# A change to a kernel

A Trainium2 kernel in raw Bass. Each change is traced through the code before it is run; then its result is given, and at the end why.

## The inputs

From the reference program:

~~~python
kernel_name = 'mk_decoder_postln_d2_seqx_r4_792e1f'
~~~

The reference program's inputs, by name, type and shape:

~~~text
x: float32 [8, 256, 256]
ctx_768: float32 [8, 256, 192]
L0_attn_W_qkv: float32 [256, 768]
L0_attn_b_qkv: float32 [768]
L0_attn_W_vconv: float32 [256, 3]
L0_xattn_Wv: float32 [128, 256]
L0_xattn_bv: float32 [128]
L0_xattn_Wt: float32 [128, 192]
L0_xattn_bt: float32 [128]
L0_ffn_w1_w: float32 [1024, 256]
L0_ffn_w1_s: float32 [1024]
L0_ffn_w2_w: float32 [1024, 256]
L0_ffn_w2_s: float32 [1024]
L0_ffn_h1_w: float32 [1024, 1024]
L0_ffn_h1_s: float32 [1024]
L0_ffn_h2_w: float32 [1024, 1024]
L0_ffn_h2_s: float32 [1024]
L0_ffn_w3_w: float32 [256, 1024]
L0_ffn_w3_s: float32 [256]
L1_attn_Wqkv: float32 [768, 256]
L1_attn_bqkv: float32 [768]
L1_attn_Wout: float32 [256, 256]
L1_attn_bout: float32 [256]
L1_attn_proj: float32 [16, 16, 64]
L1_xattn_Wq: float32 [256, 256]
L1_xattn_bq: float32 [256]
L1_xattn_Wk: float32 [192, 256]
L1_xattn_bk: float32 [256]
L1_xattn_Wv: float32 [192, 256]
L1_xattn_bv: float32 [256]
L1_xattn_Wo: float32 [256, 256]
L1_xattn_bo: float32 [256]
L1_ffn_gate_w: float32 [256, 8]
L1_ffn_w1: float32 [8, 256, 1024]
L1_ffn_b1: float32 [8, 1024]
L1_ffn_w2: float32 [8, 1024, 256]
L1_ffn_b2: float32 [8, 256]
~~~

## The kernel

This version passes the check below. Parts that the changes do not touch are left out, as marked.

~~~python
from contextlib import ExitStack
import numpy as np
import concourse.bass as bass
from concourse import mybir
F32 = mybir.dt.float32
F32R = mybir.dt.float32r
U32 = mybir.dt.uint32
ALU = mybir.AluOpType
ACT = mybir.ActivationFunctionType
AX = mybir.AxisListType
P = 128
B, S, D = 8, 256, 256
DC = 192
TT = S // P
NT = B * TT
KC = D // P
CK = DC // 2
HID = 1024
FC = HID // P
NH, DH, M = 16, 16, 64
NE = 8
SB = 512
# ... lines 23 to 28 left out
VW = 34
VH = 3
NVT = -(-NH // VH)
CW = 1024
TOPK = 2
BT = 256
XPB = B * S // BT
NBK = (TOPK * B * S - NE) // BT + NE
NONE = 1 << 20
class Engine:
    def __init__(self, sem):
        self.sem, self.count, self.queue = sem, 0, []
    def do(self, instruction, after=(), signal=None):
        if signal is None:
            self.count += 1
            signal = (self.sem, 1, self.count)
        self.queue.append((list(after), instruction, signal))
        return (signal[0], signal[2])
    def quiet(self, instruction, after=()):
        self.queue.append((list(after), instruction, None))
    def last(self):
        return (self.sem, self.count)
    def play(self, eng):
        seen = {}
        for after, instruction, signal in self.queue:
            for sem, value in after:
                if value > seen.get(id(sem), 0):
                    eng.wait_ge(sem, value)
# ... lines 57 to 60 left out
class Turns:
    def __init__(self, buffers, after=()):
        self.free = [(b, list(after)) for b in buffers]
    def take(self):
        return self.free.pop(0)
    def give(self, buffer, readers):
        self.free.append((buffer, list(readers)))
def build(nc, a, out):
# ... lines 69 to 72 left out
    with ctx:
        def sem(name):
            return ctx.enter_context(nc.semaphore(name))
        def sb(name, shape, dt=F32, scope=ctx, side="left"):
            return scope.enter_context(nc.sbuf_tensor(name, shape, dt, side=side))
# ... lines 78 to 80 left out
        banks = Turns([ctx.enter_context(nc.psum_tensor(f"bank{i}", [P, 512], F32)) for i in range(8)])
        loads = {}
        def load(name, dst, src, after=()):
            if name not in loads:
                loads[name] = [sem(f"l_{name}"), 0]
            loads[name][1] += 16
# ... lines 87 to 104 stand in the diff
                n = src.shape[0]
                fn = lambda e, dst=dst, src=src, n=n: e.transpose(dst, src, ident[0:n, 0:n])
                if i < len(parts) - 1:
                    pe.quiet(fn, after if i == 0 else ())
                else:
                    tok = pe.do(fn, after if i == 0 else ())
            return tok
        def act_do(o, i, func, after=(), **kw):
            return act.do(lambda e: e.activation(o, i, func, **kw), after)
        def tt(eng, o, x, y, op, after=()):
            return eng.do(lambda e: e.tensor_tensor(o, x, y, op), after)
        def ts(eng, o, x, s1, s2, op0, op1=None, after=()):
            if op1 is None:
                return eng.do(lambda e: e.tensor_scalar(o, x, s1, s2, op0), after)
            return eng.do(lambda e: e.tensor_scalar(o, x, s1, s2, op0, op1), after)
        def stt(o, x, s, y, op0, op1, after=(), **kw):
            return dve.do(lambda e: e.scalar_tensor_tensor(out=o, in0=x, scalar=s, in1=y, op0=op0, op1=op1, **kw),
                          after)
        def copy(eng, o, i, after=()):
            return eng.do(lambda e: e.tensor_copy(o, i), after)
        def f(ap):
            return ap.bitcast(F32)
# ... lines 127 to 140 left out
        def split_pool(hi, lo, x, after):
            t_hi = ts(pool, hi, x, 1.0, 0.0, ALU.mult, ALU.add, after=after)
            t_lo = tt(pool, lo, x, f(hi), ALU.subtract, [t_hi])
            return [t_hi, t_lo]
        def fence():
            return [x.last() for x in (pe, act, dve, pool)]
        x_tok = sb("x_tok", [P, NT, D])
        ident = sb("ident", [P, P])
        ones = sb("ones", [P, P])
        ln_stats = sb("ln_stats", [P, 2, TT, 6])
        ln_mv = sb("ln_mv", [P, 2, TT, 2])
        ln_rstd = sb("ln_rstd", [P, 2, TT])
# ... lines 153 to 157 left out
        before = sb("before", [P, P])
# ... lines 159 to 168 left out
        ctx_t = Turns([[sb(f"ctx_{n}{i}", [CK, 2, S], F32R, mid) for n in ("hi", "lo")] for i in range(2)])
        x_rows = nc.dram_tensor("x_rows", (B * S, D), F32, kind="Internal").ap()
        y_rows = nc.dram_tensor("y_rows", (TOPK * B * S, D), F32, kind="Internal").ap()
# ... lines 172 to 179 left out
            return buf[:, c, b * S:(b + 1) * S]
        def xt_tile(b, t):
            c0 = b * S + t * P
            return [(xt_hi[:, c, c0:c0 + P], xt_lo[:, c, c0:c0 + P]) for c in range(KC)]
# ... lines 184 to 205 stand in the diff
            t_tr = transposes(bank, [(bank[:, c * S + t * P:c * S + (t + 1) * P],
                                      x_tok[:, b * TT + t, c * P:(c + 1) * P])
                                     for c in range(KC) for t in range(TT)], [t_x, t_const, *free])
            hi = xt_hi[:, :, b * S:(b + 1) * S]
            lo = xt_lo[:, :, b * S:(b + 1) * S]
            done = split_bank(hi, lo, bank[:, :].rearrange("p (c t) -> p c t", c=KC), [t_tr, *xt_readers])
# ... lines 212 to 214 left out
        def weights(split, hi, lo, source, after=()):
# ... lines 216 to 223 left out
        def at(round_, gen):
            plan.append((round_, len(plan), gen))
# ... lines 226 to 237 left out
        wqkv = [sb(f"wqkv_{n}", [P, KC, 3 * D], F32R, early) for n in ("hi", "lo")]
# ... lines 239 to 261 left out
        qa = [[sb(f"qa_{n}{i}", [P, KC, S], F32R, early) for n in ("hi", "lo")] for i in range(2)]
        ka = [[sb(f"ka_{n}{i}", [P, KC, S], F32R, early) for n in ("hi", "lo")] for i in range(2)]
# ... lines 264 to 267 left out
        ctok_t = Turns([[sb(f"ctok_{n}{i}", [P, TT, D], F32R, early) for n in ("hi", "lo")] for i in range(2)])
        sm_t = Turns([sb(f"scoreA{i}", [P, 3 * P], F32, early) for i in range(2)])
        pa_t = Turns([sb(f"probA{i}", [P, 3 * P], F32, early) for i in range(2)])
        pta_t = Turns([[sb(f"probTA_{n}{i}", [P, 3 * P], F32R, early) for n in ("hi", "lo")] for i in range(2)])
# ... lines 272 to 381 left out
        wv_b = [sb(f"bwv_{n}", [P, KC, P], F32R, early) for n in ("hi", "lo")]
        wt_b = [sb(f"bwt_{n}", [CK, 2, P], F32R, early) for n in ("hi", "lo")]
# ... lines 384 to 400 left out
        vt_t = Turns([[sb(f"vt_{n}{i}", [P, 2, S], F32R, early) for n in ("hi", "lo")] for i in range(4)])
# ... lines 402 to 479 left out
        wraw_t = Turns([(i, sb(f"wraw{i}", [P, CW], F32, late, "right")) for i in range(3)], t_early)
        wpiece_t = Turns([[sb(f"wpiece_{n}{i}", [P, CW], F32R, late, "right") for n in ("hi", "lo")] for i in range(3)], t_early)
        hid = [[sb(f"hid{i}_{n}", [P, FC, SB], F32R, late, "right") for n in ("hi", "lo")] for i in range(2)]
        hf_t = Turns([sb(f"hf{i}", [P, SB], F32, late, "right") for i in range(2)], t_early)
        sg_t = Turns([sb(f"sg{i}", [P, SB], F32, late, "right") for i in range(2)], t_early)
# ... lines 485 to 495 left out
        def ffn():
# ... lines 497 to 504 left out
            for s in range(NSB):
# ... lines 506 to 568 left out
                for bi, b in enumerate(seqs):
# ... lines 570 to 582 left out
                    for t in range(TT):
                        t_y = tt(dve, r[:, t, :], bank[:, t * D:(t + 1) * D], s3b[:, :], ALU.mult,
                                 [t_mm, *t_scl, *r_free])
                    banks.give(bank, [t_y])
                    t_r = tt(dve, r[:, :, :], r[:, :, :], x_tok[:, b * TT:(b + 1) * TT, :], ALU.add,
                             [t_y, *x_ready[b]])
                    yield from layernorm(b, r, [t_r], [t_mm])
                for (wh, wl), _ in halves:
                    wpiece_t.give((wh, wl), [t_mm])
                hid_readers[0] = [t_mm]
        at(0, ffn())
        run()
        late.close()
# ... lines 596 to 627 stand in the diff
            for i, bank in enumerate(accs):
                t_e = act_do(acc_sb[:, 2 * i:2 * i + 2, :], bank[:, :].rearrange("p (j s) -> p j s", j=2),
                             ACT.Identity, [t_acc, *s_free])
                banks.give(bank, [t_e])
                toks.append(t_e)
# ... lines 633 to 663 stand in the diff
                                     for c in range(KC) for t in range(TT)], [t_ct, *free])
            ctok2_t.give(ctok, [t_tr])
            (ch, cl), ct_free = cT_t.take()
            t_cs = split_bank(ch[:, :, :], cl[:, :, :], bank[:, :].rearrange("p (c s) -> p c s", c=KC),
                              [t_tr, *ct_free])
# ... lines 669 to 671 left out
            for t in range(TT):
                t_y = product(bank[:, t * D:(t + 1) * D],
# ... lines 674 to 689 left out
        sbd = lambda name, shape, dt=F32: sb(name, shape, dt, dpart, "right")
# ... lines 691 to 707 left out
        state_d = {}
        def prelude_d(b):
            ((qh, ql), (kh, kl)), qk_free = qk_t.take()
            need = [*xt_ready[b], *t_dw, *t_db]
            toks = []
            for which, (hi, lo) in enumerate(((qh, ql), (kh, kl))):
                bank, free = banks.take()
                for c in range(KC):
                    col = (which * KC + c) * P
                    t_mm = product(bank[:, c * S:(c + 1) * S],
                                   [((dw[0][:, k, col:col + P], dw[1][:, k, col:col + P]),
                                     (xt(xt_hi, b, k), xt(xt_lo, b, k))) for k in range(KC)], [*need, *free])
                reads = split_biased([(hi[:, c, :], lo[:, c, :], bank[:, c * S:(c + 1) * S],
                                       dbias[:, which * KC + c:which * KC + c + 1]) for c in range(KC)],
# ... lines 722 to 728 stand in the diff
                               [(sh, (dw[0][:, k, 2 * D:3 * D], dw[1][:, k, 2 * D:3 * D]))
                                for k, sh in enumerate(xt_tile(b, t))], free)
            vf, vf_free = vf_t.take()
            for t in range(TT):
                t_vf = tt(dve, vf[:, t, :], bank[:, t * D:(t + 1) * D], dbv[:, :], ALU.add, [t_mm, *vf_free, *t_late])
            banks.give(bank, [t_vf])
            xb, xb_free = xb_t.take()
# ... lines 736 to 750 stand in the diff
            pair_bufs, f_free = feat_t.take()
            feat_hi, feat_lo = pair_bufs
            (qfh, kfh), (qfl, kfl) = ((x[:, 0, :], x[:, 1, :]) for x in pair_bufs)
            bank, free = banks.take()
            for w, (hi, lo) in enumerate((st["q"], st["k"])):
                t_f = product(bank[:, w * S:(w + 1) * S],
                              [((proj[0][:, j, :], proj[1][:, j, :]), (hi[:, c, :], lo[:, c, :]))],
                              [*st["qk_ready"], *t_dp, *free])
# ... lines 759 to 761 left out
            t_hi = act_do(feat_hi[:, :, :], both, ACT.Relu, [t_f, *f_free])
# ... lines 763 to 782 left out
            for g, ((ah, al), awm, t_h) in enumerate(aws):
                t_l = tt(dve, al[:, :], awm[:, :], f(ah[:, :]), ALU.subtract, [t_h])
                awm_t.give(awm, [t_h, t_l])
                aws[g] = ((ah, al), [t_h, t_l])
            yield
            if j == 0:
                st["accs"] = [banks.take() for _ in range(3)]
            for g in range(2):
                h = 2 * j + g
                (ah, al), ready = aws[g]
# ... lines 793 to 800 stand in the diff
            first_of_tile = h % VH == 0
            last_of_tile = h % VH == VH - 1 or h == NH - 1
            terms = [(t, w, cols) for t, hi, lo, cols in parts for w in (lo, hi)]
# ... lines 804 to 827 stand in the diff
        epart = ExitStack()
        sbe = lambda name, shape, dt=F32: sb(name, shape, dt, epart, "right")
        NS4 = 4
# ... lines 831 to 851 left out
        scale_e = float(DH) ** -0.5
        state_e = {}
        def prelude_e(b):
# ... lines 855 to 859 left out
            for half in range(2):
# ... lines 861 to 868 left out
                for j in range(2):
                    n = 2 * half + j
                    t_m = act_do(qm[:, j, :], bank[:, j * S:(j + 1) * S], ACT.Identity, [t_mm, *t_eb, *m_free],
                                 scale=low_rows[:, 0:1], bias=ebias[:, 2 * NS4 + n:2 * NS4 + n + 1])
                for j in range(2):
                    n = 2 * half + j
                    t_q = stt(qs[:, n, :], bank[:, j * S:(j + 1) * S], ebias[:, n:n + 1], f(qm[:, j, :]),
                              ALU.add, ALU.subtract, [t_m, *q_free])
                toks = [t_m, t_q]
# ... lines 878 to 885 stand in the diff
                    n = 2 * half + j
                    t_mm = product(bank[:, j * S:(j + 1) * S],
                                   [((ek[0][:, k, n * P:(n + 1) * P], ek[1][:, k, n * P:(n + 1) * P]),
                                     (cxh[:, k, :], cxl[:, k, :])) for k in range(2)], [*t_cx, *free])
                toks = split_biased([(kh[:, n, :], kl[:, n, :], bank[:, (n % 2) * S:(n % 2 + 1) * S],
                                      ebias[:, NS4 + n:NS4 + n + 1]) for n in (2 * half, 2 * half + 1)],
# ... lines 892 to 898 stand in the diff
                               [((cxh[:, k, t * P:(t + 1) * P], cxl[:, k, t * P:(t + 1) * P]),
                                 (ev[0][:, k, :], ev[1][:, k, :])) for k in range(2)], free)
            ctx_t.give((cxh, cxl), [t_mm])
            vf, vf_free = vf_t.take()
            for t in range(TT):
                t_vf = tt(dve, vf[:, t, :], bank[:, t * D:(t + 1) * D], ebv[:, :], ALU.add, [t_mm, *t_eb, *vf_free])
            banks.give(bank, [t_vf])
            xb, xb_free = xb_t.take()
# ... lines 907 to 913 stand in the diff
            qs, (kh, kl) = st["q"], st["k"]
            bank, free = banks.take()
            for t in range(TT):
                o = bank[:, t * S:(t + 1) * S]
                q = qs[rows, n, t * P:(t + 1) * P]
                t_s = matmuls([(o, q, kl[rows, n, :]), (o, q, kh[rows, n, :])], [*st["qk_ready"], *free])
            if h == NH - 1:
                qs_t.give(qs, [t_s])
                ks_t.give((kh, kl), [t_s])
            sc, sc_free = se_t.take()
            small, sm_free = sme_t.take()
# ... lines 925 to 939 stand in the diff
            bank, free = banks.take()
            t_t = transposes(bank, [(bank[:, kt * S + t * P:kt * S + (t + 1) * P], pr[:, t, kt * P:(kt + 1) * P])
                                    for kt in range(TT) for t in range(TT)], [t_p, *free])
            pe_t.give(pr, [t_t])
            (ph, pl), pt_free = pte_t.take()
            both = bank[:, :].rearrange("p (k s) -> p k s", k=TT)
            t_hi = act_do(ph[:, :, :], both, ACT.Identity, [t_t, *pt_free])
            yield
            ready = [t_hi, tt(dve, pl[:, :, :], both, f(ph[:, :, :]), ALU.subtract, [t_hi])]
            banks.give(bank, ready)
            yield
            if h == 0:
# ... lines 952 to 959 stand in the diff
        ridx_t = Turns([(sbe(f"ridx{i}", [P, TT, NE], U32), sbe(f"slot{i}", [P, TT, TOPK], U32)) for i in range(2)],
                       t_d)
        t_seen = [t_rt[-1]]
        t_codes, t_rows = [], []
        def route(b):
            t_store = sp.do(lambda e: e.dma_start(
                x_rows[b * S:(b + 1) * S, :].rearrange("(t p) d -> p t d", p=P), x_tok[:, b * TT:(b + 1) * TT, :]),
# ... lines 967 to 969 left out
            t_x = tt(pool, xtf[:, :, :], f(xt_hi[:, :, b * S:(b + 1) * S]), f(xt_lo[:, :, b * S:(b + 1) * S]), ALU.add,
# ... lines 971 to 1048 left out
            xs = x_tok[:, b * TT:(b + 1) * TT, :]
            t_a = tt(dve, xs, bank[:, :].rearrange("p (t d) -> p t d", t=TT), xs, ALU.add,
                     [t_b, t_store, *x_ready[b], *xt_ready[b]])
            banks.give(bank, [t_a])
            x_ready[b] = [t_a]
        def finish_e(b):
# ... lines 1055 to 1066 stand in the diff
        mid.close()
        t_e = fence()
        fpart = ExitStack()
# ... lines 1070 to 1084 stand in the diff
        past = sbf("past", [P, NE])
        expert_of = sbf("expert_of", [P, NBK])
        row_stats = sbf("row_stats", [P, 4])
        row_i = sbf("row_i", [P, 1], U32)
        wrow_i = sbf("wrow_i", [P, NBK], U32)
        block_codes = sbf("block_codes", [NBK, BT], U32)
        block_codes_f = sbf("block_codes_f", [NBK, BT])
# ... lines 1092 to 1101 left out
        bank, free = banks.take()
# ... lines 1103 to 1110 left out
        t_p = ts(dve, past[:, :], ends[:, :], row_no[:, 0:1], None, ALU.is_le, after=[t_n])
        t_p = dve.do(lambda e: e.tensor_reduce(row_stats[:, 0:1], past[:, :], AX.X, ALU.add), [t_p])
        t_p = tt(dve, past[:, :], past[:, :], ends[:, :], ALU.mult, [t_p])
        t_p = dve.do(lambda e: e.tensor_reduce(row_stats[:, 1:2], past[:, :], AX.X, ALU.max), [t_p])
        t_p = stt(row_stats[:, 2:3], row_stats[:, 0:1], float(XPB), row_no[:, :], ALU.mult, ALU.add, [t_p])
        t_p = tt(dve, row_stats[:, 2:3], row_stats[:, 2:3], row_stats[:, 1:2], ALU.subtract, [t_p])
        t_p = ts(dve, row_i[:, :], row_stats[:, 2:3], float(NE * XPB), None, ALU.min, after=[t_p])
# ... lines 1118 to 1120 left out
        for i in range(1, NE - 1):
            t_w = stt(expert_of[:, :], block_no[:, :], ends[:, i:i + 1], expert_of[:, :], ALU.is_ge, ALU.add, [t_w])
        t_w = ts(dve, wrow_i[:, :], expert_of[:, :], float(P), row_no[:, 0:1], ALU.mult, ALU.add, after=[t_w])
        raws = {}
        def gather_weights(j):
            (i, raw1), free1 = w1r_t.take()
            (i2, raw2), free2 = w2r_t.take()
            t_1 = gather(f"w1raw{i}", raw1[:, :], a["F_w1"], wrow_i[:, j:j + 1], [t_w, *free1])
# ... lines 1129 to 1135 stand in the diff
                                for t in range(BR)], [t_c, *free])
        t_c = copy(dve, code_f[:, :], bank[:, 0:BR * NBK], [t_t])
        banks.give(bank, [t_c])
        t_slot = copy(dve, slot_i[:, :], code_f[:, :], [t_c])
        t_f = ts(dve, token_f[:, :], code_f[:, :], float(B * S), float(-B * S), ALU.is_ge, ALU.mult, after=[t_c])
        t_f = tt(dve, token_f[:, :], token_f[:, :], code_f[:, :], ALU.add, [t_f])
        t_tok = ts(dve, token_i[:, :], token_f[:, :], float(B * S - 1), None, ALU.min, after=[t_f])
        xgs, xgTs, split_ws, ybanks = {}, {}, {}, {}
        t_y_rows = []
        def gather_x(j):
            (i, xg), free = xg_t.take()
            for t in range(BR):
                t_g = gather(f"xg{i}", xg[:, t, :], x_rows, token_i[:, t * NBK + j:t * NBK + j + 1],
                             [t_tok, *t_rows, *free])
            xgs[j] = (i, xg, t_g)
        def block_x(j):
            i, xg, t_g = xgs.pop(j)
            bank, free = banks.take()
            t_tr = transposes(bank, [(bank[:, c * BT + t * P:c * BT + (t + 1) * P], xg[:, t, c * P:(c + 1) * P])
                                     for c in range(KC) for t in range(BR)], [t_g, *free])
            xg_t.give((i, xg), [t_tr])
            (xh, xl), x_free = xg_split_t.take()
            toks = split_bank(xh[:, :, :], xl[:, :, :], bank[:, :].rearrange("p (c t) -> p c t", c=KC),
                              [t_tr, *x_free])
            banks.give(bank, toks)
# ... lines 1161 to 1196 stand in the diff
                t_g = act_do(gf[:, u * BT:(u + 1) * BT], bank[:, u * BT:(u + 1) * BT], ACT.Gelu, [t_mm, *gf_free],
                             bias=bias)
            banks.give(bank, [t_g])
# ... lines 1200 to 1211 stand in the diff
            ybank, free = ybanks[j]
            for u in range(PAIR):
                fc = q * PAIR + u
                for t in range(BR):
                    o = ybank[:, t * D:(t + 1) * D]
# ... lines 1217 to 1236 stand in the diff
                    ysb[:, t, :], None, bounds_check=TOPK * B * S - 1, oob_is_err=False),
                    [t_s, t_slot], signal_for(f"y_rows{n}"))
# ... lines 1239 to 1265 stand in the diff
                                        x_tok[:, b * TT:(b + 1) * TT, :]), x_ready[b], (out_sem, 16, stored[0]))
        stored = [0]
        for b in range(B):
            at(b, combine(b))
# ... lines 1270 to 1272 left out
        def _(e):
            pe.play(e)
        @block.scalar
        def _(e):
            act.play(e)
        @block.vector
        def _(e):
            dve.play(e)
        @block.gpsimd
        def _(e):
            pool.play(e)
        @block.sync
        def _(e):
            sp.play(e)
# ... lines 1287 to 1293 stand in the diff
    g = {k: np.asarray(v) for k, v in inputs.items()}
    def rows(w, n=P):
        return w.reshape(w.shape[0] // n, n, *w.shape[1:]).swapaxes(0, 1)
    def cols(v):
        return v.reshape(-1, P).T
    def wide(v):
        return np.broadcast_to(v, (P, v.shape[0]))
# ... lines 1301 to 1303 left out
    tri = np.tril(np.ones((P, P), np.float32))
    L0, L1 = "L0_", "L1_"
    w12 = np.stack([g[L0 + "ffn_w1_w"].T.reshape(KC, P, 4, 2, P), g[L0 + "ffn_w2_w"].T.reshape(KC, P, 4, 2, P)])
    w12 = w12.transpose(3, 2, 0, 4, 1, 5).reshape(4, P, CW)
    square = [g[L0 + f"ffn_{n}_w"].T.reshape(FC, P, FC, P).transpose(2, 1, 0, 3).reshape(FC, P, CW) for n in ("h1", "h2")]
    w3 = g[L0 + "ffn_w3_w"].T.reshape(2, 4, P, D).transpose(0, 2, 1, 3).reshape(2, P, CW)
    proj = np.zeros((P, NH // 2, 2, M), np.float32)
# ... lines 1311 to 1316 stand in the diff
        .astype(np.float32),
        "mask_d": np.concatenate([tri.T, np.ones((P, P), np.float32), tri.T], 1),
        "low_rows": (np.arange(P) % 32 >= 16).astype(np.float32)[:, None],
        "iota8": np.broadcast_to(np.arange(NE, dtype=np.float32), (P, NE)),
        "x": rows(g["x"].reshape(B * S, D)),
        "xT": rows(g["x"].reshape(B * S, D).T),
        "ctxT": rows(g["ctx_768"].reshape(B * S, DC).T, CK),
# ... lines 1324 to 1339 left out
        "E_wk": rows(slots(g[L1 + "xattn_Wk"]), CK),
        "E_b": np.concatenate([cols(slots(g[L1 + "xattn_bq"])), cols(slots(g[L1 + "xattn_bk"]))], 1),
        "E_wv": rows(g[L1 + "xattn_Wv"], CK),
        "E_bv": wide(g[L1 + "xattn_bv"]),
        "E_wo": rows(g[L1 + "xattn_Wo"]),
        "E_bo": wide(g[L1 + "xattn_bo"]),
        "gate_w": rows(g[L1 + "ffn_gate_w"]),
# ... lines 1347 to 1352 stand in the diff
        "row_no": np.arange(P, dtype=np.float32)[:, None],
        "F_b2": g[L1 + "ffn_b2"],
    }
    nc = _bacc.Bacc("TRN2", target_bir_lowering=False, num_devices=1)
    arrays = {f"in_{k}": np.ascontiguousarray(v) for k, v in laid.items()}
# ... lines 1358 to 1363 left out
~~~

## The check

Each version is built for the chip and then run in the instruction-level simulator with its race detector on. The run must end, and the outputs must be finite and agree with the reference within bounds. A version can fail by a data race, a semaphore race, a deadlock, NaN or inf, wrong values, a read of memory that it has not written, or a refusal by the build. The simulator fills memory that was never written with NaN and refuses most reads of bytes that still belong to an earlier tile.

## Change 1, to the kernel above

~~~diff
--- before.py
+++ after.py
@@ -87,18 +87,19 @@
             return sp.do(lambda e: e.dma_start(dst, src), after, (loads[name][0], 16, loads[name][1]))
         def matmuls(terms, after=()):
             n = len(terms)
-            for i, (o, st, mv) in enumerate(terms):
+            for i, (o, st, mv, *own) in enumerate(terms):
                 def mm(e, o=o, st=st, mv=mv, i=i):
                     return e.matmul(o, st, mv, start=(i == 0), stop=(i == n - 1))
+                need = [*(after if i == 0 else ()), *(own[0] if own else ())]
                 if i < n - 1:
-                    pe.quiet(mm, after if i == 0 else ())
+                    pe.quiet(mm, need)
                 else:
-                    tok = pe.do(mm, after if i == 0 else ())
+                    tok = pe.do(mm, need)
             return tok
         def product(o, pairs, after=()):
             terms = []
-            for (sh, sl), (mh, ml) in pairs:
-                terms += [(o, sl, mh), (o, sh, ml), (o, sh, mh)]
+            for (sh, sl), (mh, ml), *own in pairs:
+                terms += [(o, sl, mh, *own), (o, sh, ml), (o, sh, mh)]
             return matmuls(terms, after)
         def transposes(bank, parts, after=()):
             for i, (dst, src) in enumerate(parts):
@@ -184,22 +185,29 @@
         x_ready = [None] * B
         xt_ready = [None] * B
         ln_turn = [0]
+        ln_readers = [[], []]
         def layernorm(b, r, r_ready, xt_readers, last=False):
             i = ln_turn[0] % 2
             ln_turn[0] += 1
             for t in range(TT):
                 t_st = dve.do(lambda e, t=t: e.bn_stats(ln_stats[:, i, t, :], r[:, t, :]), r_ready if t == 0 else ())
             for t in range(TT):
-                t_mv = dve.do(lambda e, t=t: e.bn_aggr(ln_mv[:, i, t, :], ln_stats[:, i, t, :]), [t_st])
+                t_mv = dve.do(lambda e, t=t: e.bn_aggr(ln_mv[:, i, t, :], ln_stats[:, i, t, :]),
+                              [t_st, *ln_readers[i]])
             t_ve = ts(dve, ln_rstd[:, i, :], ln_mv[:, i, :, 1], EPS_LN, None, ALU.add, after=[t_mv])
             t_rs = tt(pool, ln_rstd[:, i, :], ln_rstd[:, i, :], minus_half[:, 0:TT], ALU.pow, [t_ve, t_const])
             yield
+            if last:
+                t_s = stt(ln_mv[:, i, :, 0], ln_mv[:, i, :, 0], -1.0, ln_rstd[:, i, :], ALU.mult, ALU.mult, [t_rs])
+                for t in range(TT):
+                    t_x = act_do(x_tok[:, b * TT + t, :], r[:, t, :], ACT.Identity, [t_s],
+                                 scale=ln_rstd[:, i, t:t + 1], bias=ln_mv[:, i, t, 0:1])
+                x_ready[b] = ln_readers[i] = [t_x]
+                return
             for t in range(TT):
                 t_x = ts(dve, x_tok[:, b * TT + t, :], r[:, t, :], ln_mv[:, i, t, 0:1], ln_rstd[:, i, t:t + 1],
                          ALU.subtract, ALU.mult, after=[t_rs])
             x_ready[b] = [t_x]
-            if last:
-                return
             r_bufs.give(r, [t_x])
             yield
             bank, free = banks.take()
@@ -596,32 +604,33 @@
         t_late = fence()
         part = ExitStack()
         sbp = lambda name, shape, dt=F32, scope=part, side="left": sb(name, shape, dt, scope, side)
-        vpad2_t = Turns([sbp(f"vheads{i}", [P, TT, NH, P], F32R) for i in range(1)])
+        v_heads = sbp("v_heads", [P, TT, NH, P], F32R)
         acc_sb_t = Turns([sbp(f"accT{i}", [P, NVT, S]) for i in range(1)])
         ctok2_t = Turns([sbp(f"ctxtok{i}", [P, TT, D]) for i in range(2)])
-        sum_t = Turns([sbp(f"csum{i}", [P, NH, DH]) for i in range(2)])
         rin_t = Turns([sbp(f"crin{i}", [P, NH]) for i in range(2)])
         cT_t = Turns([[sbp(f"ctxT_{n}{i}", [P, KC, S], F32R) for n in ("hi", "lo")] for i in range(1)])
-        vf_t = Turns([sbp(f"vf{i}", [P, TT, D]) for i in range(1)])
+        join = sbp("join", [P, VH * (DH + 1)])
+        t_join = load("join", join[:, :], a["join"], t_late)
+        vf_t = Turns([sbp(f"vf{i}", [P, TT, D]) for i in range(2)])
         xb_t = Turns([sbp(f"xb{i}", [P, TT, D]) for i in range(2)])
-        t_vheads = []
-        for v, _ in vpad2_t.free:
-            t_z = pool.do(lambda e, v=v: e.memset(f(v[:, :, :, :]), 0.0), t_late)
-            for g in range(VH):
-                heads = v[:, :, g::VH, g * VW + 2 * DH:g * VW + 2 * DH + 1]
-                t_z = pool.do(lambda e, heads=heads: e.memset(f(heads), 1.0), [t_z])
-            t_vheads.append(t_z)
-        def place_values(v, vf, after):
-            toks = []
-            for g in range(VH):
-                nh = len(range(g, NH, VH))
-                for t in range(TT):
-                    src = vf[:, t, :].rearrange("p (h d) -> p h d", h=NH)[:, g::VH, :]
-                    hi = v[:, t, g::VH, g * VW:g * VW + DH]
-                    lo = v[:, t, g::VH, g * VW + DH:g * VW + 2 * DH]
-                    t_hi = copy(dve, hi, src, after)
-                    toks.append(tt(dve, lo, src, f(hi), ALU.subtract, [t_hi]))
-            return toks
+        t_z = pool.do(lambda e: e.memset(f(v_heads[:, :, :, :]), 0.0), t_late)
+        for g in range(VH):
+            heads = v_heads[:, :, g::VH, g * VW + 2 * DH:g * VW + 2 * DH + 1]
+            t_z = pool.do(lambda e, heads=heads: e.memset(f(heads), 1.0), [t_z])
+        v_readers = [[t_z] for _ in range(NVT)]
+        def place(state, b, i):
+            st = state[b]
+            n = min(VH, NH - i * VH)
+            step = P + VW if n > 1 else P
+            cols = v_heads[:, :, :, :].rearrange("p t h c -> p t (h c)")[:, :, i * VH * P:i * VH * P + n * step]
+            cols = cols.rearrange("p t (h c) -> p t h c", h=n)
+            hi, lo = cols[:, :, :, 0:DH], cols[:, :, :, DH:2 * DH]
+            src = st["vf"][:, :, i * VH * DH:(i * VH + n) * DH].rearrange("p t (h d) -> p t h d", h=n)
+            st["v_ready"][i] = split_pool(hi, lo, src, [st["t_vf"], *v_readers[i]])
+            if i == NVT - 1:
+                vf_t.give(st["vf"], [pool.last()])
+            return
+            yield
         def finish_heads(b, accs, t_acc, delta, wo, t_wo, xb, t_xb, xt_readers, then=None):
             acc_sb, s_free = acc_sb_t.take()
             toks = []
@@ -633,31 +642,21 @@
             yield
             ctok, c_free = ctok2_t.take()
             for t in range(TT):
-                csum, cs_free = sum_t.take()
                 rin, ri_free = rin_t.take()
-                h0 = 0
-                for tiles in ((0, 1, 2), (3, 4, 5)):
-                    nh = min(NH, (tiles[-1] + 1) * VH) - tiles[0] * VH
-                    bank, free = banks.take()
-                    parts = []
-                    for j, tile in enumerate(tiles):
-                        rows = VW * min(VH, NH - tile * VH)
-                        parts.append((bank[:, j * VH * VW:j * VH * VW + rows], acc_sb[0:rows, tile, t * P:(t + 1) * P]))
-                    t_tr = transposes(bank, parts, [*toks, *free])
-                    view = bank[:, 0:nh * VW].rearrange("p (h w) -> p h w", w=VW)
-                    hi_lo = view[:, :, 0:2 * DH].rearrange("p h (two d) -> p h d two", two=2)
-                    t_sum = dve.do(lambda e, csum=csum, h0=h0, nh=nh, hi_lo=hi_lo: e.tensor_reduce(
-                        csum[:, h0:h0 + nh, :], hi_lo, AX.X, ALU.add), [t_tr, *cs_free])
-                    t_den = ts(dve, rin[:, h0:h0 + nh], view[:, :, 2 * DH], delta, None, ALU.add,
-                               after=[t_tr, *ri_free])
-                    banks.give(bank, [t_sum, t_den])
-                    h0 += nh
+                bank, free = banks.take()
+                for i in range(NVT):
+                    n = min(VH, NH - i * VH)
+                    c0 = i * VH * (DH + 1)
+                    t_g = matmuls([(bank[:, c0:c0 + n * (DH + 1)], acc_sb[0:n * VW, i, t * P:(t + 1) * P],
+                                    join[0:n * VW, 0:n * (DH + 1)])], [*toks, t_join, *free])
+                view = bank[:, 0:NH * (DH + 1)].rearrange("p (h w) -> p h w", h=NH)
+                t_den = ts(dve, rin[:, :], view[:, :, DH], delta, None, ALU.add, after=[t_g, *ri_free])
                 t_ri = dve.do(lambda e, rin=rin: e.reciprocal(rin[:, :], rin[:, :]), [t_den])
-                t_ct = tt(dve, ctok[:, t, :].rearrange("p (h d) -> p h d", h=NH), csum[:, :, :],
-                          rin[:, :, None].to_broadcast([P, NH, DH]), ALU.mult, [t_ri, t_sum, *c_free])
-                sum_t.give(csum, [t_ct])
+                t_ct = tt(dve, ctok[:, t, :].rearrange("p (h d) -> p h d", h=NH), view[:, :, 0:DH],
+                          rin[:, :, None].to_broadcast([P, NH, DH]), ALU.mult, [t_ri, *c_free])
+                banks.give(bank, [t_ct])
                 rin_t.give(rin, [t_ct])
-            acc_sb_t.give(acc_sb, [t_tr])
+            acc_sb_t.give(acc_sb, [t_g])
             yield
             bank, free = banks.take()
             t_tr = transposes(bank, [(bank[:, c * S + t * P:c * S + (t + 1) * P], ctok[:, t, c * P:(c + 1) * P])
@@ -722,7 +721,7 @@
                                      [t_mm, *t_db, *qk_free])
                 banks.give(bank, reads)
                 toks += reads
-            yield
+                yield
             bank, free = banks.take()
             for t in range(TT):
                 t_mm = product(bank[:, t * D:(t + 1) * D],
@@ -736,15 +735,8 @@
             for t in range(TT):
                 t_xb = tt(pool, xb[:, t, :], x_tok[:, b * TT + t, :], dbo[:, :], ALU.add,
                           [*x_ready[b], *t_db, *xb_free, *t_late])
-            state_d[b] = dict(q=(qh, ql), k=(kh, kl), qk_ready=toks, vf=vf, t_vf=t_vf, xb=xb, t_xb=t_xb, xt_last=t_mm)
-        def place(state, b, zeroed):
-            st = state[b]
-            v, v_free = vpad2_t.take()
-            st["v"] = v
-            st["v_ready"] = place_values(v, st["vf"], [st["t_vf"], *v_free, *zeroed])
-            vf_t.give(st["vf"], st["v_ready"])
-            return
-            yield
+            state_d[b] = dict(q=(qh, ql), k=(kh, kl), qk_ready=toks, vf=vf, t_vf=t_vf, xb=xb, t_xb=t_xb, xt_last=t_mm,
+                           v_ready=[None] * NVT)
         def pair_d(b, j):
             st = state_d[b]
             c = 2 * j // (NH // KC)
@@ -793,8 +785,6 @@
                 weighted_values(st, h, [(0, ah[:, 0:S], al[:, 0:S], slice(0, S)),
                                         (1, ah[:, S:S + P], al[:, S:S + P], slice(P, S))], ready)
                 aw_t.give((ah, al), [pe.last()])
-            if j == NH // 2 - 1:
-                vpad2_t.give(st["v"], [pe.last()])
         def weighted_values(st, h, parts, ready):
             bank, bank_free = st["accs"][h // VH // 2]
             base = (h // VH % 2) * S
@@ -804,24 +794,29 @@
             for i, (t, w, cols) in enumerate(terms):
                 o = bank[:, base + cols.start:base + cols.stop]
                 mm = lambda e, o=o, t=t, w=w, i=i: e.matmul(
-                    o, st["v"][:, t, h, :], w, start=(first_of_tile and i == 0),
+                    o, v_heads[:, t, h, :], w, start=(first_of_tile and i == 0),
                     stop=(last_of_tile and i == len(terms) - 1), skip_group_check=True)
-                after = [*ready, *st["v_ready"], *bank_free] if i == 0 else ()
+                after = [*ready, *st["v_ready"][h // VH], *bank_free] if i == 0 else ()
                 if i == len(terms) - 1:
                     pe.do(mm, after)
                 else:
                     pe.quiet(mm, after)
+            if last_of_tile:
+                v_readers[h // VH] = [pe.last()]
         def finish_d(b):
             st = state_d[b]
             yield from finish_heads(b, [x for x, _ in st["accs"]], pe.last(), DELTA, dwo, t_dwo,
                                     st["xb"], st["t_xb"], [st["xt_last"]])
         per_b = NH // 2
+        first_d = 3
         for b in range(B):
-            at(max(0, 2 + per_b * b - 3), prelude_d(b))
+            base = first_d + per_b * b
+            at(base - 3, prelude_d(b))
             for j in range(per_b):
-                at(2 + per_b * b + j, pair_d(b, j))
-            at(2 + per_b * b + 3, place(state_d, b, t_vheads))
-            at(2 + per_b * b + per_b + 3, finish_d(b))
+                at(base + j, pair_d(b, j))
+            for i in range(NVT):
+                at(base + min(VH * i + 2, NH - 1) // 2 - 1 if b else base - 1 + i // 3, place(state_d, b, i))
+            at(base + per_b + 3, finish_d(b))
         run()
         dpart.close()
         t_d = fence()
@@ -878,8 +873,8 @@
                 banks.give(bank, toks)
                 qm_t.give(qm, toks)
                 ready += toks
+                yield
             t_xt = t_mm
-            yield
             for half in range(2):
                 bank, free = banks.take()
                 for j in range(2):
@@ -892,7 +887,7 @@
                                     [t_mm, *t_eb, *k_free])
                 banks.give(bank, toks)
                 ready += toks
-            yield
+                yield
             bank, free = banks.take()
             for t in range(TT):
                 t_mm = product(bank[:, t * D:(t + 1) * D],
@@ -907,7 +902,8 @@
             for t in range(TT):
                 t_xb = tt(pool, xb[:, t, :], x_tok[:, b * TT + t, :], ebo[:, :], ALU.add,
                           [*x_ready[b], *t_eb, *xb_free])
-            state_e[b] = dict(q=qs, k=(kh, kl), qk_ready=ready, vf=vf, t_vf=t_vf, xb=xb, t_xb=t_xb, xt_last=t_xt)
+            state_e[b] = dict(q=qs, k=(kh, kl), qk_ready=ready, vf=vf, t_vf=t_vf, xb=xb, t_xb=t_xb, xt_last=t_xt,
+                           v_ready=[None] * NVT)
         def head_e(b, h):
             st = state_e[b]
             rows, n = slice(32 * (h % 4), 32 * (h % 4) + 32), h // 4
@@ -925,15 +921,17 @@
             mx, nmx = small[:, 0:TT], small[:, TT:2 * TT]
             lim = CLAMP / scale_e
             yield
-            t_c = ts(dve, sc[:, :, :], bank[:, :].rearrange("p (t s) -> p t s", t=TT), lim, -lim, ALU.min, ALU.max,
-                     after=[t_s, *sc_free])
+            for t in range(TT):
+                t_c = dve.do(lambda e, t=t: e.tensor_scalar(sc[:, t, :], bank[:, t * S:(t + 1) * S], lim, None, ALU.min,
+                                                            ALU.max, accum_out=mx[:, t:t + 1]),
+                             [t_s, *sc_free, *sm_free])
             banks.give(bank, [t_c])
-            t_mx = dve.do(lambda e: e.tensor_reduce(mx, sc[:, :, :], AX.X, ALU.max), [t_c, *sm_free])
-            t_nm = ts(dve, nmx, mx, -scale_e, None, ALU.mult, after=[t_mx])
+            t_nm = ts(dve, nmx, mx, -lim, -scale_e, ALU.max, ALU.mult, after=[t_c])
+            t_cl = ts(pool, sc[:, :, :], sc[:, :, :], lim, -lim, ALU.min, ALU.max, after=[t_c])
             yield
             pr, p_free = pe_t.take()
             for t in range(TT):
-                t_p = act_do(pr[:, t, :], sc[:, t, :], ACT.Exp, [t_nm, *p_free], scale=scale_e, bias=nmx[:, t:t + 1])
+                t_p = act_do(pr[:, t, :], sc[:, t, :], ACT.Exp, [t_nm, t_cl, *p_free], scale=scale_e, bias=nmx[:, t:t + 1])
             se_t.give(sc, [t_p])
             sme_t.give(small, [t_p])
             yield
@@ -952,8 +950,6 @@
                 st["accs"] = [banks.take() for _ in range(3)]
             weighted_values(st, h, [(kt, ph[:, kt, :], pl[:, kt, :], slice(0, S)) for kt in range(TT)], ready)
             pte_t.give((ph, pl), [pe.last()])
-            if h == NH - 1:
-                vpad2_t.give(st["v"], [pe.last()])
         xtf_t = Turns([sbe(f"xtf{i}", [P, KC, S]) for i in range(1)], t_d)
         rt_t = Turns([sbe(f"route{i}", [P, TT, 13, NE]) for i in range(2)], t_d)
         gT_t = Turns([sbe("gatesT", [NE, S])], t_d)
@@ -1055,12 +1051,15 @@
             st = state_e[b]
             yield from finish_heads(b, [x for x, _ in st["accs"]], pe.last(), 0.0, eo, t_eo,
                                     st["xb"], st["t_xb"], [st["xt_last"]], route)
+        first_e = 10
         for b in range(B):
-            at(max(0, 4 + NH * b - 5), prelude_e(b))
+            base = first_e + NH * b
+            at(base - 10, prelude_e(b))
             for h in range(NH):
-                at(4 + NH * b + h, head_e(b, h))
-            at(4 + NH * b + 4, place(state_e, b, []))
-            at(4 + NH * b + NH + 4, finish_e(b))
+                at(base + h, head_e(b, h))
+            for i in range(NVT):
+                at(base + min(VH * i + 2, NH - 1) - 6, place(state_e, b, i))
+            at(base + NH + 4, finish_e(b))
         run()
         epart.close()
         part.close()
@@ -1070,15 +1069,17 @@
         sbf = lambda name, shape, dt=F32: sb(name, shape, dt, fpart, "right")
         BR = BT // P
         PAIR = 2
+        NQ = FC // PAIR
+        AHEAD = 2
         W1C = KC * HID + FC
-        w1r_t = Turns([(i, sbf(f"w1raw{i}", [P, W1C])) for i in range(3)], t_e)
-        w2r_t = Turns([(i, sbf(f"w2raw{i}", [P, FC * D])) for i in range(3)], t_e)
-        w1_t = Turns([[sbf(f"w1_{n}{i}", [P, KC, HID], F32R) for n in ("hi", "lo")] for i in range(2)], t_e)
-        w2_t = Turns([[sbf(f"w2_{n}{i}", [P, FC, D], F32R) for n in ("hi", "lo")] for i in range(2)], t_e)
-        xg_t = Turns([(i, sbf(f"xg{i}", [P, BR, D])) for i in range(3)], t_e)
+        w1r_t = Turns([(i, sbf(f"w1raw{i}", [P, W1C])) for i in range(4)], t_e)
+        w2r_t = Turns([(i, sbf(f"w2raw{i}", [P, FC * D])) for i in range(4)], t_e)
+        w1_t = Turns([[sbf(f"w1_{n}{i}", [P, KC, PAIR * P], F32R) for n in ("hi", "lo")] for i in range(4)], t_e)
+        w2_t = Turns([[sbf(f"w2_{n}{i}", [P, PAIR, D], F32R) for n in ("hi", "lo")] for i in range(6)], t_e)
+        xg_t = Turns([(i, sbf(f"xg{i}", [P, BR, D])) for i in range(4)], t_e)
         xg_split_t = Turns([[sbf(f"xgT_{n}{i}", [P, KC, BT], F32R) for n in ("hi", "lo")] for i in range(2)], t_e)
         gf_t = Turns([sbf(f"gf{i}", [P, PAIR * BT]) for i in range(2)], t_e)
-        gh_t = Turns([[sbf(f"gh_{n}{i}", [P, PAIR, BT], F32R) for n in ("hi", "lo")] for i in range(3)], t_e)
+        gh_t = Turns([[sbf(f"gh_{n}{i}", [P, PAIR, BT], F32R) for n in ("hi", "lo")] for i in range(4)], t_e)
         ysb_t = Turns([(i, sbf(f"yblock{i}", [P, BR, D])) for i in range(3)], t_e)
         counts = sbf("counts", [P, NE])
         ends = sbf("ends", [P, NE])
@@ -1129,7 +1130,6 @@
             t_2 = gather(f"w2raw{i2}", raw2[:, :], a["F_w2"], wrow_i[:, j:j + 1], [t_w, *free2])
             raws[j] = (i, raw1, t_1, i2, raw2, t_2)
         gather_weights(0)
-        gather_weights(1)
         t_c = copy(dve, block_codes_f[:, :], block_codes[:, :], [t_bc])
         bank, free = banks.take()
         t_t = transposes(bank, [(bank[:, t * NBK:(t + 1) * NBK], block_codes_f[:, t * P:(t + 1) * P])
@@ -1161,36 +1161,35 @@
             xgTs[j] = ((xh, xl), toks)
         def split_w(j, q):
             i, raw1, t_1, i2, raw2, t_2 = raws[j]
-            if q == 0:
-                split_ws[j] = (w1_t.take(), w2_t.take(), [])
-            ((h1, l1), free1), ((h2, l2), free2), toks = split_ws[j]
-            cols = slice(q * PAIR * P, (q + 1) * PAIR * P)
-            w1 = raw1[:, 0:KC * HID].rearrange("p (k n) -> p k n", k=KC)[:, :, cols]
-            fcs = slice(q * PAIR, (q + 1) * PAIR)
-            w2 = raw2[:, :].rearrange("p (k n) -> p k n", k=FC)[:, fcs, :]
-            t_h1 = act_do(h1[:, :, cols], w1, ACT.Identity, [t_1, *free1])
-            t_h2 = act_do(h2[:, fcs, :], w2, ACT.Identity, [t_2, *free2])
-            t_l1 = tt(dve, l1[:, :, cols], w1, f(h1[:, :, cols]), ALU.subtract, [t_h1, t_1])
-            t_l2 = tt(pool, l2[:, fcs, :], w2, f(h2[:, fcs, :]), ALU.subtract, [t_h2, t_2])
-            toks.append(([t_h1, t_l1], [t_h2, t_l2]))
+            (h1, l1), free1 = w1_t.take()
+            (h2, l2), free2 = w2_t.take()
+            w1 = raw1[:, 0:KC * HID].rearrange("p (k n) -> p k n", k=KC)[:, :, q * PAIR * P:(q + 1) * PAIR * P]
+            w2 = raw2[:, q * PAIR * D:(q + 1) * PAIR * D].rearrange("p (k n) -> p k n", k=PAIR)
+            t_h1 = act_do(h1[:, :, :], w1, ACT.Identity, [t_1, *free1])
+            t_h2 = act_do(h2[:, :, :], w2, ACT.Identity, [t_2, *free2])
+            t_l1 = tt(dve, l1[:, :, :], w1, f(h1[:, :, :]), ALU.subtract, [t_h1, t_1])
+            t_l2 = [tt(eng, l2[:, u, :], w2[:, u, :], f(h2[:, u, :]), ALU.subtract, [t_h2, t_2])
+                    for u, eng in enumerate((dve, pool))]
+            split_ws[(j, q)] = ((h1, l1), [t_h1, t_l1], (h2, l2), [t_h2, *t_l2])
         def block_pair(j, q):
             if q == 0:
-                if j + 2 < NBK:
-                    gather_weights(j + 2)
-                    gather_x(j + 2)
-            if j + 1 < NBK:
-                split_w(j + 1, q)
-                if q == PAIR:
-                    block_x(j + 1)
-            ((h1, l1), _), ((h2, l2), _), w_ready = split_ws[j]
+                if j + 3 < NBK:
+                    gather_weights(j + 3)
+                    gather_x(j + 3)
+            ahead = (j * NQ + q + AHEAD) // NQ, (q + AHEAD) % NQ
+            if ahead[0] < NBK:
+                split_w(*ahead)
+            if q == NQ - 2 and j + 1 < NBK:
+                block_x(j + 1)
+            (h1, l1), w1_ready, (h2, l2), w2_ready = split_ws.pop((j, q))
             (xh, xl), x_ready_j = xgTs[j]
             i, raw1, _, i2, raw2, _ = raws[j]
             bank, free = banks.take()
             for u in range(PAIR):
-                fcols = slice((q * PAIR + u) * P, (q * PAIR + u + 1) * P)
+                fcols = slice(u * P, (u + 1) * P)
                 t_mm = product(bank[:, u * BT:(u + 1) * BT],
                                [((h1[:, k, fcols], l1[:, k, fcols]), (xh[:, k, :], xl[:, k, :])) for k in range(KC)],
-                               [*x_ready_j, *w_ready[q][0], *free])
+                               [*x_ready_j, *w1_ready, *free])
             gf, gf_free = gf_t.take()
             for u in range(PAIR):
                 bias = raw1[:, KC * HID + q * PAIR + u:KC * HID + q * PAIR + u + 1]
@@ -1200,12 +1199,13 @@
             (gh, gl), g_free = gh_t.take()
             ready = split_dve(gh[:, :, :], gl[:, :, :], gf[:, :].rearrange("p (u s) -> p u s", u=PAIR), [t_g, *g_free])
             gf_t.give(gf, ready)
-            last = q == FC // PAIR - 1
+            w1_t.give((h1, l1), [t_mm])
+            last = q == NQ - 1
             if last:
-                w1_t.give((h1, l1), [t_mm])
                 xg_split_t.give((xh, xl), [t_mm])
                 w1r_t.give((i, raw1), [t_g])
-                w2r_t.give((i2, raw2), w_ready[q][1])
+                w2r_t.give((i2, raw2), w2_ready)
+            yield
             yield
             if q == 0:
                 ybanks[j] = banks.take()
@@ -1217,20 +1217,21 @@
                     st = slice(t * P, (t + 1) * P)
                     for n, (hh, ww) in enumerate(((gl, h2), (gh, l2), (gh, h2))):
                         mm = lambda e, o=o, st=st, hh=hh, ww=ww, n=n, t=t, u=u, fc=fc: e.matmul(
-                            o, hh[:, u, st], ww[:, fc, :], start=(fc == 0 and n == 0 and t == 0),
+                            o, hh[:, u, st], ww[:, u, :], start=(fc == 0 and n == 0 and t == 0),
                             stop=(fc == FC - 1 and n == 2), skip_group_check=True)
-                        after = [*ready, *w_ready[q][1], *free] if n == 0 else ()
+                        after = [*ready, *w2_ready, *free] if n == 0 else ()
                         if n == 2 and t == BR - 1 and u == PAIR - 1:
                             t_y = pe.do(mm, after)
                         else:
                             pe.quiet(mm, after)
             gh_t.give((gh, gl), [t_y])
+            w2_t.give((h2, l2), [t_y])
             if not last:
                 return
-            w2_t.give((h2, l2), [t_y])
             (n, ysb), y_free = ysb_t.take()
             t_s = act_do(ysb[:, :, :], ybank[:, :].rearrange("p (t d) -> p t d", t=BR), ACT.Identity, [t_y, *y_free])
             banks.give(ybank, [t_s])
+            yield
             for t in range(BR):
                 t_o = pool.do(lambda e, t=t: e.indirect_dma_start(
                     y_rows, bass.IndirectOffsetOnAxis(ap=slot_i[:, t * NBK + j:t * NBK + j + 1], axis=0),
@@ -1239,27 +1240,34 @@
             ysb_t.give((n, ysb), [t_o])
             t_y_rows[:] = [*t_y_rows[-2:], t_o]
         gather_x(0)
-        gather_x(1)
-        for q in range(FC // PAIR):
+        for j in (1, 2):
+            gather_weights(j)
+            gather_x(j)
+        for q in range(AHEAD):
             split_w(0, q)
         block_x(0)
         for j in range(NBK):
-            for q in range(FC // PAIR):
-                at((FC // PAIR) * j + q, block_pair(j, q))
+            for q in range(NQ):
+                at(NQ * j + q, block_pair(j, q))
         run()
-        yc_t = Turns([(i, sbf(f"yc{i}", [P, TOPK, TT, D])) for i in range(2)], t_e)
+        fpart.close()
+        t_f = fence()
+        cpart = ExitStack()
+        ycs = [sb(f"yc{b}", [P, TOPK, TT, D], F32, cpart, "right") for b in range(B)]
+        yc_ready = []
+        for b in range(B):
+            for k in range(TOPK):
+                t_l = load(f"yc{b}", ycs[b][:, k, :, :],
+                           y_rows.rearrange("(k b t p) d -> k b p t d", k=TOPK, b=B, t=TT)[k, b], [*t_y_rows, *t_f])
+            yc_ready.append(t_l)
         def combine(b):
-            (i, yc), free = yc_t.take()
-            for k in range(TOPK):
-                t_l = load(f"yc{i}", yc[:, k, :, :],
-                           y_rows.rearrange("(k b t p) d -> k b p t d", k=TOPK, b=B, t=TT)[k, b], [*t_y_rows, *free])
+            yc, t_l = ycs[b], yc_ready[b]
             for t in range(TT):
                 for k in range(TOPK):
                     n = b * TT + t
                     t_a = stt(x_tok[:, n, :], yc[:, k, t, :], shares[:, n, k:k + 1], x_tok[:, n, :], ALU.mult, ALU.add,
                               [t_l, *x_ready[b]])
                     x_ready[b] = [t_a]
-            yc_t.give((i, yc), [t_a])
             yield from layernorm(b, x_tok[:, b * TT:(b + 1) * TT, :], [t_a], [], last=True)
             stored[0] += 16
             sp.do(lambda e: e.dma_start(out[b * TT:(b + 1) * TT].rearrange("t p d -> p t d"),
@@ -1287,7 +1295,7 @@
             e.wait_ge(out_sem, stored[0])
             for s, value in dram_sems.values():
                 e.wait_ge(s, value)
-        fpart.close()
+        cpart.close()
 def kernel(**inputs):
     import concourse.bacc as _bacc
     from concourse.bass_utils import run_bass_kernel_spmd as _run
@@ -1311,6 +1319,12 @@
     for h in range(NH):
         r = h % (P // DH) * DH
         proj[r:r + DH, h // 2, h % 2, :] = g[L1 + "attn_proj"][h]
+    join = np.zeros((P, VH, DH + 1), np.float32)
+    for n in range(VH):
+        for d in range(DH):
+            join[n * VW + d, n, d] = join[n * VW + DH + d, n, d] = 1
+        join[n * VW + 2 * DH, n, DH] = 1
+    join = join.reshape(P, VH * (DH + 1))
     laid = {
         "ident": np.eye(P, dtype=np.float32),
         "mask_a": np.concatenate([np.where(tri > 0, 0, MASKED), np.zeros((P, P)), np.where(tri > 0, 0, MASKED)], 1)
@@ -1347,6 +1361,7 @@
         "F_w1": np.concatenate([g[L1 + "ffn_w1"].reshape(NE, KC, P, HID).transpose(0, 2, 1, 3).reshape(NE * P, KC * HID),
                                 g[L1 + "ffn_b1"].reshape(NE, FC, P).transpose(0, 2, 1).reshape(NE * P, FC)], 1),
         "F_w2": g[L1 + "ffn_w2"].reshape(NE, FC, P, D).transpose(0, 2, 1, 3).reshape(NE * P, FC * D),
+        "join": join,
         "before": np.triu(np.ones((P, P), np.float32), 1),
         "codes": np.arange(TOPK * B * S, dtype=np.uint32).reshape(TOPK, NT, P).transpose(2, 1, 0),
         "block_no": np.broadcast_to(np.arange(NBK, dtype=np.float32), (P, NBK)),
~~~

### Trace

**Step 1. Hunks in order.**
- `matmuls`/`product` accept an optional per-term wait list.
- `layernorm` gains `ln_readers` and a `last` path: DVE rewrites `ln_mv[...,0]`, ACT writes `x_tok`.
- `v_heads` (single) replaces `vpad2_t`; `join` is loaded; `sum_t` goes; `vf_t` has 2 buffers; `place` runs per tile on Pool.
- `finish_heads` gathers with fp32 matmuls into one bank.
- `prelude_d` and `prelude_e` have more yields; rounds move.
- `weighted_values` uses `v_ready[h // VH]` and sets `v_readers`.
- `head_e` clamps with `accum_out`, then a Pool clamp.
- The expert block has smaller split buffers, `AHEAD = 2`, and gathers 3 ahead.
- `fpart` closes before `combine`; eight `yc` buffers live in `cpart`.
- The host adds `join`.

**Step 2. matmuls.** With two-item pairs `own` is `[]`, so `need` is `after` for i=0 and empty otherwise. That equals the old behaviour.

**Step 3. layernorm last.** The value is `ln_mv0 = -mean*rstd`, then `rstd*r + bias`, which is (r-mean)*rstd. `t_s` waits `t_rs`; ACT waits `t_s`, a later DVE count than `bn_stats` and the `stt` writes of x_tok. ACT input and output are the same elements, in place. Could turn n+2 overwrite `ln_mv` or `ln_rstd` under ACT? combine(b) sets `ln_readers[i]` in round b+1, and combine(b+2) starts in round b+2, where `bn_aggr` waits on it. `t_ve` follows on DVE and the Pool write waits `t_ve`. The store waits `x_ready[b] = [t_x]`, and ACT is FIFO, so both halves are covered.

**Step 4. place addressing.** NVT=6. For i=0, n=3, step=162, the slice is 0:486; local head g lands at g*162 = g*128+g*34, matching column `g * VW` of head g. For i=4 the slice is 1536:2022, inside 2048. For i=5, n=1, it is 1920:2048, head 15, g=0. The source slice is 240:256. Patterns have three free dims [2,3,16], which the Trainium skill's three 3-D layout for tensor_tensor holds. The Pool engine touches only SBUF here. `t_lo` waits `t_hi`; each partition is served by one core anyway.

**Step 5. Is v_ready set before use in D?** Prelude rounds are base-3 (q), base-2 (k), base-1 (v and `state_d`). For b=0, places 0..2 come at base-1, the same round as the state. This needs older generators to be stepped first; the body of `run` is left out. A printed line bears on it: `head_e` has five yields, so head 15 emits its values at base+20, the same round as `finish_e` at base+NH+4, which reads `pe.last()` and `accs`. That already needs the lower-index generator first. The prelude is registered before place, so the same order serves.
For b>0, places are at base+0,1,3,4,6,6; the first heads 0,3,6,9,12,15 belong to pairs 0,1,3,4,6,7 and emit values some rounds later. The previous code placed everything at +3, so that delay was at least 3.

**Step 6. Overwrite of v_heads.** Tile i in sequence b+1 is placed at base+8+j-1 = base+j+7, while its last read is emitted at about base+j+4 (finish is at base+11). `v_readers[i] = [pe.last()]` is thus fresh. In E, place is at base+16+last-6 = base+last+10, against base+last+5 for the read. For the first use in E, the readers are D's last PE tokens. For D's first use they are `[t_z]`, after the final chained memset.

**Step 7. Pools running dry.** vf in D: taken base-1, given base+6, next take base+7. In E: taken about base-6, given base+9, next take about base+10. Two buffers suffice. qs/ks: taken base-10, given base+15, the take after next is base+22. xb in E: third take about base+26, with the give a few rounds after base+20; the exact give is left out, but the stages shown (accs, gather, transpose, product) reach about 23 or 24.

**Step 8. finish_heads gather.** Output columns are 5*51+17 = 272, inside a bank. K is 102 or 34 rows, M=128. Row n*34+d and n*34+16+d feed column n*17+d, and row n*34+32 feeds n*17+16. Row 33 has weight 0 and holds 0 from the memset, so no NaN. `acc_sb` is written over all partitions by ACT. Both operands are F32. Each matmul is its own start/stop group, so clearing bits loses nothing. `t_join` is waited on. DVE takes one PSUM input. `banks.give(bank, [t_ct])` follows `t_den` through `t_ri`. `acc_sb` is released by the last matmul.

**Step 9. head_e.** Out is min(x, lim), accumulated by max into `mx[:, t:t+1]`; then `max(mx,-lim)*-scale`. This equals the maximum of the clamped values. Softmax does not depend on the exact offset, so a different accumulator seed of modest size would do no harm. Pool applies the lower clamp in place after `t_c`; Exp waits `t_nm` and `t_cl`. `sm_free` has moved onto the first writer of mx. The exact builder meaning of op1 with `accum_out` is not printed.

**Step 10. Expert pools.** Let r = 4j+q.
- w1: 2 held, round r takes one for r+2 and gives r: at most 3 of 4.
- w2: taken r-2, given r+2: 4 or 5 of 6.
- gh: at most 3 of 4.
- Raw: at q=0 holds j, j+1, j+2, takes j+3: 4 of 4.
- xg: j+1, j+2, j+3: 3 of 4.
- xgT: 2 of 2, j released at q=3 and j+2 wanted later.

`split_w(*ahead)` for (22,3) gives 23, refused by `ahead[0] < NBK`. Raw 0,1,2 exist before round 0.

**Step 11. Expert ordering.** raw1 is released by gelu `t_g`, which waits `t_mm`, which waits `t_l1`. raw2 is released by the ACT, DVE and Pool tokens of q=3; earlier q used the same FIFO engines. w2 pieces are released by `t_y`, after the last matmul on `ww[:, u, :]`; u is now local while `start` still uses fc. ybank is held 4j+2 to 4j+5.

**Step 12. Space.** Listed F pools: before 151648 plus 8192 for yc; after 149632. The attention part changes by 2048-2048+204 bytes.

**Step 13. cpart over fpart.** Are DMAs still reading ysb or slot_i when yc is loaded? Engine counts in `fence()` omit them, but `t_y_rows` keeps the last three tokens. With ysb rotating 0,1,2 they cover every `y_rows{n}` semaphore at its final value. Gathers were consumed by fenced compute. `shares` is produced in route during E, before fpart exists, so it is not there. Each `yc{b}` semaphore is awaited only at its full 32.

**Step 14. Weighing.** No fault was found. The riskiest new access is yc landing on old `fpart` buffers, closed by `[*t_y_rows, *t_f]`; next is the Pool rewrite of `v_heads`, closed by `*v_readers[i]`. Residual doubt lies in `accum_out` and the hidden `run`. The forecast is a pass.

Verdict before the run: it passes the check (chance of passing: 84 in 100).

### Result

The version failed with a data race.

~~~text
PsumBankConflict: PSUM bank conflict (core 0): PE WRITE(bank4) and the earlier DVE READ(bank4) both use PSUM bank 4, partitions 0-31, and nothing orders them: the earlier instruction is DVE instruction #1229 and engine PE is only synchronized with DVE instructions through #1223.
Prior Instruction I-17529 : DVE TensorScalarPtr out=[dt.float32@scoreE1_set+256:[[512, 128], [1, 256]], dt.float32@smallE2_set+1:[[4, 128], [1, 1]]] in=[dt.float32@bank4_set+256:[[512, 128], [1, 256]], 40000] op0=AluOpType.min reverse0=False op1=AluOpType.max reverse1=False apply_transpose=False is_tensor_scalar_addr=False is_scalar_tensor_tensor=False is_tensor_tensor_scan=False negate_second_output=False  update:S[s_dve]++1
Current Instruction I-6756 :  PE Matmult wait:S[s_act]>=523 out=[dt.float32@bank4_set:[[512, 128], [1, 128]]] in=[dt.float32@ident_set:[[128, 128], [1, 128]], dt.float32@probE1_set:[[512, 128], [1, 128]]] start_tensor_calc=True stop_tensor_calc=True is_transpose=True tile_size=(128, 128) tile_position=(0, 0) 
~~~

## Trying a fix

The message sets a PE transpose from probE1 into bank4 against an earlier DVE read of bank4, the t=1 clamp into scoreE1 and smallE2; PE has waited for DVE only through #1223, not #1229. `Engine.do` stores the lambda and `play` runs it after `build` has gone on. In `head_e` the new `lambda e, t=t:` binds only `t`, and `bank` is later rebound by `bank, free = banks.take()` before `transposes`. So the clamp reads the transpose bank instead of the score bank whose waits and release were recorded; the PE writer is likely another head's transpose. The old `ts` call evaluated its slice at once. The repair must bind the score bank when queued. `sc` and `mx` are never rebound; other printed deferred lambdas show no such rebinding.

~~~diff
--- before.py
+++ after.py
@@ -923,5 +923,5 @@
             yield
             for t in range(TT):
-                t_c = dve.do(lambda e, t=t: e.tensor_scalar(sc[:, t, :], bank[:, t * S:(t + 1) * S], lim, None, ALU.min,
+                t_c = dve.do(lambda e, t=t, bank=bank: e.tensor_scalar(sc[:, t, :], bank[:, t * S:(t + 1) * S], lim, None, ALU.min,
                                                             ALU.max, accum_out=mx[:, t:t + 1]),
                              [t_s, *sc_free, *sm_free])
~~~

With `bank=bank` each clamp reads the bank that `t_s` filled, and `banks.give(bank, [t_c])` covers that same bank, so the next writer waits for the right read. No count, buffer or space total changes. The remaining risk is a fault behind this one: the value of `accum_out` with `ALU.max`, or an ordering slip in the expert or combine part, which the failed run may not have reached. The printed waits there hold, so a pass is likely. Chance of passing: 88 in 100.

The patched version passed the check.

The pass confirms that the clamp now reads the score bank, and that nothing behind it, `accum_out` included, trips the check; the patched version was not run on a chip. The patch cures the fault: it adds one lambda default, adds no wait and gives up no part of the change. The line of `play` that calls the stored function is left out; that it runs only then is read from the queue that `do` fills and the loop in `play` that reads it. That the writer is another head's transpose is a likely reading which the pass does not test.

## Why change 1 failed

The deciding rule is Python's late binding, seen in the code: a free name in a queued lambda takes the value that it has when `play` calls the lambda. Before the change, `ts` held the access pattern as its argument `x`.

A chip would be harmed: for each head whose two `banks.take()` calls return different banks, the clamp reads a bank other than the one its scores were written to, and no wait makes up for that (not run). The Trainium skill's PSUM page adds that a TensorE write meeting a VectorE read in one bank and quadrant raises `PSUM_COLLISION` and mostly spoils the read.

The trace in hindsight. Step 9 went wrong. It followed the arithmetic, "Out is min(x, lim), accumulated by max into `mx[:, t:t+1]`", and the waits, but took for granted that `bank` in the new lambda meant the score bank. It never asked when the lambda runs. Two printed lines raise that question: `self.queue.append((list(after), instruction, signal))` stores the callable, and `dve.play(e)` stands at the end of the build. Other lambdas bind on purpose, as in `lambda e, rin=rin: e.reciprocal(rin[:, :], rin[:, :])` in `finish_heads`.

Step 14 therefore forecast a pass wrongly, and put the remaining doubt on `accum_out` and on the hidden `run`. Neither caused this failure, and the patched version passed with both unchanged. The byte totals that step 12 gives for the F pools hold on recount.

To carry over. For every queued lambda that is called later, check each free name in it for an assignment after the point of queuing, in the function or module that owns the name. A change that replaces a helper that binds its operands by argument with such a lambda needs this check. A buffer name reused by a second `take()` can make the instruction touch a buffer that its waits do not cover.
